# A change to a kernel

A Trainium2 kernel in raw Bass. Each change is traced through the code before it is run; then its result is given, and at the end why.

## The inputs

From the reference program:

~~~python
kernel_name = 'mk_decoder_postln_d2_seqx_r4_166b43'
~~~

The reference program's inputs, by name, type and shape:

~~~text
x: float32 [4, 512, 256]
ctx_768: float32 [4, 1024, 192]
L0_attn_w_attn: float32 [768, 256]
L0_attn_b_attn: float32 [768]
L0_attn_w_proj: float32 [256, 256]
L0_attn_b_proj: float32 [256]
L0_xattn_Wq: float32 [256, 256]
L0_xattn_bq: float32 [256]
L0_xattn_Wk: float32 [256, 192]
L0_xattn_bk: float32 [256]
L0_xattn_Wv: float32 [256, 192]
L0_xattn_bv: float32 [256]
L0_xattn_Wo: float32 [256, 256]
L0_xattn_bo: float32 [256]
L0_ffn_norm_gamma: float32 [256]
L0_ffn_slot_norm_gamma: float32 [256]
L0_ffn_slot_embeds: float32 [8, 128, 256]
L0_ffn_w1: float32 [8, 256, 1024]
L0_ffn_b1: float32 [8, 1024]
L0_ffn_w2: float32 [8, 1024, 256]
L0_ffn_b2: float32 [8, 256]
L1_attn_w_qkv: float32 [256, 768]
L1_attn_w_o: float32 [256, 256]
L1_xattn_wq: float32 [256, 256]
L1_xattn_bq: float32 [256]
L1_xattn_wk: float32 [192, 256]
L1_xattn_bk: float32 [256]
L1_xattn_wv: float32 [192, 256]
L1_xattn_bv: float32 [256]
L1_xattn_wo: float32 [256, 256]
L1_xattn_bo: float32 [256]
L1_ffn_ln1_g: float32 [256]
L1_ffn_ln1_b: float32 [256]
L1_ffn_ln2_g: float32 [256]
L1_ffn_ln2_b: float32 [256]
L1_ffn_Wq: float32 [256, 256]
L1_ffn_bq: float32 [256]
L1_ffn_Wk: float32 [256, 256]
L1_ffn_bk: float32 [256]
L1_ffn_Wv: float32 [256, 256]
L1_ffn_bv: float32 [256]
L1_ffn_Wp: float32 [256, 256]
L1_ffn_bp: float32 [256]
L1_ffn_gate_W: float32 [256, 8]
L1_ffn_gate_b: float32 [8]
L1_ffn_exp_W1: float32 [8, 256, 1024]
L1_ffn_exp_b1: float32 [8, 1024]
L1_ffn_exp_W2: float32 [8, 1024, 256]
L1_ffn_exp_b2: float32 [8, 256]
~~~

## The kernel

This version passes the check below. Parts that the changes do not touch are left out, as marked.

~~~python
from contextlib import ExitStack, contextmanager
from dataclasses import dataclass
import concourse.bass as bass
from concourse import mybir
import numpy as np
F32 = mybir.dt.float32
F32R = mybir.dt.float32r
BF16 = mybir.dt.bfloat16
U32 = mybir.dt.uint32
ALU = mybir.AluOpType
ACT = mybir.ActivationFunctionType
AX_X = mybir.AxisListType.X
# ... lines 13 to 15 left out
NT = T // P
# ... lines 17 to 28 left out
BANK = 512
# ... lines 30 to 35 left out
class Core:
    def __init__(self, nc, ctx, args, out):
# ... lines 38 to 40 left out
        self.psum = ctx.enter_context(nc.psum_tensor("psum", [P, 8, BANK], F32))
    def sem(self, name):
        sem = self.stage_ctx.enter_context(self.nc.semaphore(name))
        self.stage_sems.append(sem)
# ... lines 45 to 55 left out
    def keep(self, name, shape, dt=F32):
        return self.ctx.enter_context(self.nc.sbuf_tensor(name, shape, dt))
    def dram(self, name, shape, dt=F32):
        return self.nc.dram_tensor(name, shape, dt, kind="Internal").ap()
# ... lines 60 to 127 left out
def stage_norm(c, name, src, tiles, layernorm=False, affine=None, rms=None, keep_tok=None, dstT=None, out=None):
    nc = c.nc
    with ExitStack() as ctx:
        def sb(n, shape, dt=F32):
# ... lines 132 to 142 left out
        rows_ready, turned, evacuated = c.sem(f"{name}_rows_ready"), c.sem(f"{name}_turned"), c.sem(f"{name}_evacuated")
# ... lines 144 to 147 left out
        with nc.Block() as block:
# ... lines 149 to 206 left out
            if dstT is not None:
                @block.tensor
                def _(pe):
# ... lines 210 to 213 left out
                    for t in range(0, tiles, QT):
                        for k in range(DK):
                            u = t // QT * DK + k
                            wait_for(pe, evacuated, u - 7)
# ... lines 218 to 222 left out
            def _(act):
# ... lines 224 to 229 left out
                if rms:
                    if layernorm:
                        act.wait_ge(dve, 3 * tiles + 1)
                    for t in range(tiles):
                        if t >= 2:
                            act.wait_ge(evacuated, t - 1)
                        act.activation(squares[:, t % 2, :], src[:, t, :], ACT.Square,
                                       accum_out=root[:, n, t:t + 1]).then_inc(evacuated, 1)
                    act.wait_ge(evacuated, tiles)
                    act.activation(rstd[:, n, :], root[:, n, :], ACT.Sqrt).then_inc(evacuated, 1)
                    act.wait_ge(evacuated, tiles + 1)
                    act.activation(root[:, n, :], rstd[:, n, :], ACT.Copy).then_inc(rooted, 1)
                    squared = tiles + 1
                if dstT is not None:
                    for u in range(tiles // QT * DK):
                        act.wait_ge(turned, u + 1)
                        act.activation(dstT[:, u % DK, u // DK * SEQ:u // DK * SEQ + SEQ], c.psum[:, u % 8, :],
                                       ACT.Copy).then_inc(evacuated, 1)
                    act.wait_ge(evacuated, squared + tiles // QT * DK)
@staged
def stage_between(c, name, front=None, layernorm=False, affine=None, rms=None, rows_to=None,
                  project=None, out=None, prefetch=()):
    nc, a = c.nc, c.args
    with ExitStack() as ctx:
        def sb(n, shape, dt=F32):
# ... lines 255 to 263 left out
        if front and front[0] == "gather":
            _, share, place, results_dram = front
# ... lines 266 to 275 left out
        def add_jobs(n, what, src, rows_of, tiles, chunk, per):
            split, values = what
            for i, (w, b, dst) in enumerate(split):
                for m in range(DK):
                    jobs.append(("split", src, rows_of, tiles[i][0], tiles[i][1], dst, m, chunk * BANK, per))
            if values:
                for h in range(2):
                    jobs.append(("value", src, rows_of, tiles[-1][0], None, values[1], h, chunk * BANK, per))
        def weight_tiles(n, what, rows_of):
            split, values = what
            tiles = []
            for i, (w, b, _) in enumerate(split):
                tiles.append((sb(f"{n}_w{i}", [rows_of, 2, D]), sb(f"{n}_b{i}", [P, DK])))
                w_loads.append((tiles[-1][0][:, :, :], w.rearrange("(k p) n -> p k n", p=rows_of), False))
                if b is not None:
                    w_loads.append((tiles[-1][1][:, :], b.rearrange("(k p) -> p k", p=P), True))
                else:
                    no_bias.append(tiles[-1][1])
            if values:
                tiles.append((sb(f"{n}_wv", [rows_of, 2, D]), None))
                w_loads.append((tiles[-1][0][:, :, :], values[0].rearrange("(k p) n -> p k n", p=rows_of), False))
# ... lines 297 to 302 left out
        if project:
            held = sb("held", [P, HELD, 2, BANK])
# ... lines 305 to 313 left out
        with nc.Block() as block:
            @block.sync
            def _(sp):
# ... lines 317 to 322 left out
                for u, (kind, _, _, _, _, dst, part, first, per) in enumerate(jobs):
                    sp.wait_ge(bank_read, u + 1)
                    b, at = first // per, first % per
                    if kind == "split":
                        row = b * D + part * P
                        sp.dma_start(dst[:, row:row + P, at:at + BANK].rearrange("a p t -> p a t"),
# ... lines 329 to 344 left out
            def _(pool):
                for tile in no_bias:
                    pool.memset(tile[:, :], 0.0).then_inc(zeroed, 1)
                if front and front[0] == "gather":
                    for t in range(NT):
                        for x in range(2):
                            pool.indirect_dma_start(gathered[:, t, x, :], None, results_dram[:, :],
                                                    bass.IndirectOffsetOnAxis(ap=place[:, x, t:t + 1], axis=0)
                                                    ).then_inc(got[t], 16)
            @block.tensor
            def _(pe):
# ... lines 356 to 371 left out
                def products(first, end):
                    for u in range(first, end):
# ... lines 374 to 376 left out
                        for half in range(1 if kind == "split" else 2):
                            for k in range(2):
                                if kind == "split":
                                    ins = pe.matmul(c.psum[:, bank, :], w[:, k, part * P:(part + 1) * P],
                                                    src[:, k, token:token + BANK], start=k == 0, stop=k == 1)
# ... lines 382 to 439 left out
            def _(v):
# ... lines 441 to 478 left out
                                                       coef[1][:, :], ALU.mult, ALU.add).then_inc(rows_ready, 1)
                    if rms:
                        v.wait_ge(rooted, (n + 1) * (len(passes) + 1))
                        small(v.tensor_scalar(root[:, 1, own], root[:, 1, own], 1e-12, None, ALU.max))
                        small(v.reciprocal(rstd[:, 1, own], root[:, 1, own]))
                        small(v.tensor_scalar(rstd[:, 1, own], rstd[:, 1, own], float(D) ** 0.5, None, ALU.mult))
                        if n == 0:
                            v.wait_ge(coef_in, 16)
                        for t in tiles:
                            v.scalar_tensor_tensor(rows[:, t, :], c.x_tok[:, t, :], rstd[:, 1, t:t + 1], coef[0][:, :],
                                                   ALU.mult, ALU.mult).then_inc(rows_ready, 1)
                def tails(first, end):
                    nonlocal heads
                    for u in range(first, end):
                        kind, _, _, _, b, _, part, _, _ = jobs[u]
                        bank = c.psum[:, JOB_BANK + u % JOB_BANKS, :]
                        if kind == "split":
                            heads += 1
                            v.wait_ge(head_done, heads)
                            v.scalar_tensor_tensor(held[:, u % HELD, 1, :].bitcast(F32R), bank, b[:, part:part + 1],
                                                   held[:, u % HELD, 0, :], ALU.add, ALU.subtract).then_inc(bank_read, 1)
                        else:
                            v.wait_ge(bank_full, u + 1)
                            if u >= HELD:
                                v.wait_ge(stored[u % HELD], base[u % HELD] + 16 * (u // HELD))
                            v.tensor_copy(held[:, u % HELD, 0, :].rearrange("p (g t d) -> p t g d", g=GROUPS, t=2),
                                          bank.rearrange("p (t g d) -> p t g d", t=2, g=GROUPS)).then_inc(bank_read, 1)
                def add_front(n):
                    tiles = range(n * QT, n * QT + QT)
                    if front[0] == "gather":
                        for x in range(2):
                            for t in tiles:
                                if x == 0:
                                    v.wait_ge(got[t], 32)
                                else:
                                    v.wait_ge(halves, t + 1)
                                v.scalar_tensor_tensor(c.x_tok[:, t, :], gathered[:, t, x, :], share[:, t, x:x + 1],
                                                       c.x_tok[:, t, :], ALU.mult, ALU.add
                                                       ).then_inc(added if x else halves, 1)
                        return
                    for t in tiles:
                        v.wait_ge(projected, t + 1)
                        v.tensor_tensor(c.x_tok[:, t, :], c.psum[:, FRONT_BANK + t % 2, 0:D], c.x_tok[:, t, :],
                                        ALU.add).then_inc(added, 1)
                for n in range(CHUNKS + 1):
                    if n < CHUNKS:
                        if front:
                            add_front(n)
                        if normed:
                            norms(n)
                    if project:
                        if n == 0:
                            v.wait_ge(w_in, 16 * len(w_loads))
                            wait_for(v, zeroed, len(no_bias))
                        else:
                            tails(jobs_before[n - 1], jobs_before[n])
NB = 4
HELD = 4
SHARED_BANKS, PV_BANK = (0, 1, 2, 3, 4, 5, 7), 6
SHIFT_STEPS = 6
CREST = CTX_D - P
LEAST = -3.0e38
ROOT_SEED = float(0x5f3759df)
S_KINDS = ("scores", "shift", "oturn", "xturn", "split", "value")
U_KINDS = ("unit", "turn", "oproj")
@dataclass
class Attention:
    name: str
    causal: bool
    query: tuple
    key: tuple
    value: tuple
    output: tuple
    context: bool = False
    projected: bool = False
    norm: bool = True
    affine: tuple = None
    copy_to: object = None
    parts: tuple = None
    @property
    def keys(self):
        return CTX_SEQ if self.context else SEQ
    @property
    def key_tiles(self):
        return self.keys // P
    @property
    def units(self):
        if self.causal:
            return [(p, qt, 0, (qt + 1) * P) for qt in range(QT) for p in range(2)]
        return [(p, qt, k0, BANK) for p in range(2) for qt in range(QT) for k0 in range(0, self.keys, BANK)]
    def width(self, t):
        return SEQ - t * P if self.causal else SEQ
def front_pieces(layer, slot, what):
    if what == "x":
        pieces = [("xturn", slot, k) for k in range(DK)] + [("bias", slot, 0)]
        pieces += [("split", slot, ("q", m, 0)) for m in range(DK)]
        if not layer.context:
            pieces += [("split", slot, ("k", m, 0)) for m in range(DK)]
            pieces += [("value", slot, v) for v in range(QT // 2)]
        return pieces
    if what == "k":
        return [("split", slot, ("k", m, chunk)) for chunk in range(layer.keys // BANK) for m in range(DK)]
    assert what == "v"
    return [("value", slot, v) for v in range(layer.key_tiles // 2)]
def output_pieces(layer, slot, after=None):
    pieces = [("oturn", slot, 0), ("oproj", slot, 0), ("oturn", slot, 1), ("stats", slot, 0), ("oproj", slot, 1)]
    if layer.norm:
        pieces += [("stats", slot, 1), ("aggregate", slot, 0), ("apply", slot, 0)]
    else:
        pieces = [x for x in pieces if x[0] != "stats"]
    if after is not None:
        pieces += [("pre_stats", after, 0), ("pre_aggregate", after, 0), ("pre_invert", after, 0),
                   ("pre_scale", after, 0), ("pre_add", after, 0)]
    return pieces
COST = {"oturn": 450, "xturn": 450, "oproj": 1750, "split": 1750, "value": 1750}
def attention_plan(layers, pieces, contexts):
    slots = [layer for layer in layers for _ in range(BATCH)]
    groups = GROUPS * len(slots)
    plan = []
    def layer_of(n):
        return slots[n // GROUPS]
    def share(stream, done, total):
        while stream and stream[0][1] * total < done * stream[0][2]:
            plan.append(stream.pop(0)[0])
    def stream_of(events):
        whole, at, out = sum(cost for _, cost in events) or 1, 0, []
        for event, cost in events:
            out.append((event, at, whole))
            at += cost
        return out
    def body(n):
        units, own = [], [(x, COST.get(x[0], 300)) for x in pieces.get(n, ())]
        if 0 <= n + 2 < groups:
            units = stream_of([(("unit", n + 2, u), 1) for u in range(len(layer_of(n + 2).units))])
        if n < 0:
            plan.extend(x for x, _ in own)
            if n == -1:
                plan.extend([("augment", 0, 0), ("vload", 2, 0)])
                for k in range(SHIFT_STEPS):
                    plan.append(("chain", 0, k))
                    share(units, k + 1, SHIFT_STEPS)
                plan.append(("shift", 0, 0))
            plan.extend(x[0] for x in units)
            return
        if n == groups:
            last = layer_of(n - 1).key_tiles - 1
            plan.extend([("values", n - 1, last), ("drain", n - 1, 0), ("turn", n - 1, 0)])
            plan.extend(x for x, _ in own)
            return
        layer, own = layer_of(n), stream_of(own)
# ... lines 629 to 634 stand in the diff
                if n + 1 < groups:
                    plan.append(("augment", n + 1, 0))
                if n + 3 < groups:
                    plan.append(("vload", n + 3, 0))
                if NB <= n + 3 < groups:
                    plan.append(("load", n + 3, 0))
            if t == steps - 1 and n + 1 < groups:
# ... lines 642 to 651 stand in the diff
        assert not units and not own
    for n in range(-3, groups + 1):
        for event in contexts.get(n, ()):
            plan.append(event)
        body(n)
    return slots, plan
@staged
def stage_attentions(c, name, layers, pieces, contexts):
    nc, a = c.nc, c.args
    slots, plan = attention_plan(layers, pieces, contexts)
    NGT = GROUPS * len(slots)
    scale = 1.0 / float(HD) ** 0.5
    def layer_of(n):
        return slots[n // GROUPS]
    unit_at, score_at, value_at, held_at, split_at, first_split = {}, {}, {}, {}, {}, {}
    norm_at, pre_at, bias_at, ctx_at = {}, {}, {}, {}
    ring_at = {"S": {}, "U": {}}
    bank_at, users = {}, []
    for event in plan:
        kind, n, x = event
        if kind == "unit":
            unit_at[event] = len(unit_at)
        elif kind == "scores":
            score_at[n, x] = len(score_at)
        elif kind == "values":
            value_at[n, x] = len(value_at)
        elif kind == "apply":
            norm_at[n] = len(norm_at)
        elif kind == "pre_add":
            pre_at[n] = len(pre_at)
        elif kind == "context":
            ctx_at[n] = len(ctx_at)
        elif kind == "bias" and slots[n].output[1] is not None:
            bias_at[n] = len(bias_at)
        if kind in ("split", "value"):
            held_at[event] = len(held_at)
        if kind == "split":
            split_at[event] = len(split_at)
        for ring, kinds in (("S", S_KINDS), ("U", U_KINDS)):
            if kind in kinds:
                for h in range(2 if kind in ("scores", "unit") else 1):
                    ring_at[ring][event, h] = len(ring_at[ring])
                    bank_at[event, h] = len(users)
                    users.append((ring, event, h))
    with ExitStack() as ctx:
        def sb(n, shape, dt=F32):
            return ctx.enter_context(nc.sbuf_tensor(f"{name}_{n}", shape, dt))
        def sem(n):
            return c.sem(f"{name}_{n}")
        most = max(layer.keys for layer in layers)
        KT = most // P
        has_context = any(layer.context for layer in layers)
        has_affine = any(layer.affine for layer in layers)
        qs = [sb(f"q{i}", [P, 2, SEQ], F32R) for i in range(NB)]
        ks = [sb(f"k{i}", [P, 2, most], F32R) for i in range(NB)]
        v_raw = [sb(f"v_raw{i}", [P, KT, GD]) for i in range(2)]
        v_aug = [sb(f"v_aug{i}", [P, KT, GH, 32]) for i in range(2)]
        probs = [sb(f"p{i}", [P, GH, SEQ]) for i in range(2)]
        max_parts = [sb(f"max_parts{i}", [P, 2, 2, QT, most // BANK]) for i in range(2)]
# ... lines 711 to 715 left out
        oT, xT = sb("oT", [P, 2, DK, P]), sb("xT", [P, DK, SEQ])
        held = sb("held", [P, HELD, 2, BANK])
        masked = sb("masked", [P, 2, SEQ])
        whole = [sb(f"whole{i}", [P, BANK]) for i in range(2)]
        stats, mean_var, rstd = sb("stats", [P, QT, 6]), sb("mean_var", [P, QT, 2]), sb("rstd", [P, QT])
        near = sb("near", [P, 3, QT])
        if has_affine:
            pre_stats, pre_mean_var, pre_rstd = sb("pre_stats", [P, QT, 6]), sb("pre_mean_var", [P, QT, 2]), sb("pre_rstd", [P, QT])
            rows = sb("rows", [P, QT, D])
        if has_context:
            ctx_T = [sb(f"ctx_T{i}", [P, 2, CTX_SEQ]) for i in range(2)]
        weights, own_loads, later_loads, blanks, no_bias = {}, [], [], [], []
        for i, layer in enumerate(layers):
            loads = own_loads if i == 0 else later_loads
            def fetch(key, w, padded):
                tile = weights[layer.name, key] = sb(f"{layer.name}_w{key}", [P, DK, D])
                if padded:
                    loads.append((tile[:, 0, :], w[0:P, :], False))
                    loads.append((tile[0:CREST, 1, :], w[P:CTX_D, :], False))
                    blanks.append(tile[CREST:P, 1, :])
                else:
                    loads.append((tile[:, :, :], w.rearrange("(k p) n -> p k n", p=P), False))
            for key, (w, b), padded in (("q", layer.query, False), ("k", layer.key, layer.context)):
                if layer.projected:
                    continue
                fetch(key, w, padded)
                tile = weights[layer.name, "b" + key] = sb(f"{layer.name}_b{key}", [P, DK])
                loads.append((tile[:, :], b.rearrange("(k p) -> p k", p=P), True))
            if not layer.projected:
                fetch("v", layer.value[0], layer.context)
            fetch("o", layer.output[0], False)
            tile = weights[layer.name, "bv"] = sb(f"{layer.name}_bv", [P, D])
            if layer.value[1] is not None:
                loads.append((tile[:, :], layer.value[1].partition_broadcast(P), False))
            else:
                no_bias.append(tile[:, :])
            if layer.output[1] is not None:
                tile = weights[layer.name, "bo"] = sb(f"{layer.name}_bo", [P, D])
                loads.append((tile[:, :], layer.output[1].partition_broadcast(P), False))
            if layer.affine:
                for j, key in enumerate(("gain", "add")):
                    tile = weights[layer.name, key] = sb(f"{layer.name}_{key}", [P, D])
                    loads.append((tile[:, :], layer.affine[j].partition_broadcast(P), False))
        own_in, later_in, cleared = sem("own_in"), sem("later_in"), sem("cleared")
        ctx_in = [sem(f"ctx_in{i}") for i in range(2)]
        stack_in = [sem(f"stack_in{i}") for i in range(NB)]
        v_in = [sem(f"v_in{i}") for i in range(2)]
        stored = [sem(f"stored{i}") for i in range(HELD)]
        augmented = sem("augmented")
        chained, value_done = sem("chained"), sem("value_done")
        drained, normalised = sem("drained"), sem("normalised")
        ring_full = {"S": sem("score_ring_full"), "U": sem("unit_ring_full")}
        ring_read = {"S": sem("score_ring_read"), "U": sem("unit_ring_read")}
        head_done, tail_done, biased = sem("head_done"), sem("tail_done"), sem("biased")
        measured, aggregated, rooted, applied = sem("measured"), sem("aggregated"), sem("rooted"), sem("applied")
        pre_done, pre_inverted, rows_ready, copied = sem("pre_done"), sem("pre_inverted"), sem("rows_ready"), sem("copied")
# ... lines 772 to 779 stand in the diff
            return bank_of(event, h)
        def wait_evacuated(eng, event, h=0):
            ring = ring_of(event)
            eng.wait_ge(ring_read[ring], ring_at[ring][event, h] + 1)
        def evacuated(ins, event):
            ins.then_inc(ring_read[ring_of(event)], 1)
        def filled(ins, event):
            ins.then_inc(ring_full[ring_of(event)], 1)
        def wait_bank(eng, event):
            before = {}
            for h in range(2 if event[0] in ("scores", "unit") else 1):
                at = bank_at[event, h] - len(SHARED_BANKS)
                if at >= 0:
                    ring, *own = users[at]
                    before[ring] = ring_at[ring][tuple(own)] + 1
            for ring, count in before.items():
                eng.wait_ge(ring_read[ring], count)
        def wait_weights(eng, slot):
            if slots[slot] is layers[0]:
                eng.wait_ge(own_in, 16 * len(own_loads))
            else:
                eng.wait_ge(later_in, 16 * len(later_loads))
        def keys_of(n):
            keys = layer_of(n).keys
            return ks[n % NB][:, :, :].rearrange("p i t -> p (i t)")[:, 0:2 * keys].rearrange("p (i t) -> p i t", i=2)
        def pre_norm(slot):
            return slots[slot].affine is not None
        def before_x(slot):
            return slot - BATCH if slot >= BATCH else None
        def x_of(slot):
            return c.x_tok[:, slot % BATCH * QT:(slot % BATCH + 1) * QT, :]
        def jobs_of(slot):
            return [at for event, at in held_at.items() if event[1] == slot]
        with nc.Block() as block:
            @block.sync
            def _(sp):
                def fetch_weights(loads, done):
                    for dst, src, columns in loads:
                        sp.dma_start(dst, src, allow_slow_non_contiguous=columns).then_inc(done, 16)
                if not layers[0].projected:
                    fetch_weights(own_loads, own_in)
                def context(slot):
                    i = ctx_at[slot]
                    first = slot % BATCH * CTX_SEQ
                    if i >= 2:
                        before = [s for s in ctx_at if ctx_at[s] == i - 2][0]
                        sp.wait_ge(ring_full["S"], max(at for (event, _), at in ring_at["S"].items() if event[1] == before and (
                            event[0] == "value" or event[0] == "split" and event[2][0] == "k")) + 1)
                    sp.dma_start(ctx_T[i % 2][:, 0, :], a["ctxT"][0:P, first:first + CTX_SEQ]).then_inc(ctx_in[i % 2], 16)
                    sp.dma_start(ctx_T[i % 2][0:CREST, 1, :], a["ctxT"][P:CTX_D, first:first + CTX_SEQ]
                                 ).then_inc(ctx_in[i % 2], 16)
                def wait_stored(slot):
                    for i in range(HELD):
                        jobs = [at for at in jobs_of(slot) if at % HELD == i]
                        if jobs:
                            sp.wait_ge(stored[i], 16 * (max(jobs) // HELD + 1))
                def load(n):
                    layer, slot = layer_of(n), n // GROUPS
# ... lines 838 to 840 left out
                    if n >= NB:
                        sp.wait_ge(ring_full["S"], ring_at["S"][("scores", n - NB, (layer_of(n - NB).key_tiles - 1, 1)), 1] + 1)
# ... lines 843 to 853 left out
                def load_values(n):
                    layer, slot = layer_of(n), n // GROUPS
# ... lines 856 to 860 left out
                    sp.dma_start(v_raw[n % 2][:, 0:layer.key_tiles, :], v_dram[b * GROUPS + g, :, :, :]).then_inc(v_in[n % 2], 16)
                def store(event):
# ... lines 863 to 865 left out
                    if kind == "split":
# ... lines 867 to 870 left out
                        sp.dma_start(dram[:, row:row + P, chunk * BANK:(chunk + 1) * BANK].rearrange("a p t -> p a t"),
# ... lines 872 to 878 left out
                for event in plan:
# ... lines 880 to 894 left out
            def _(pool):
# ... lines 896 to 904 left out
                def augment(n):
                    layer, g, kt = layer_of(n), n % GROUPS, layer_of(n).key_tiles
# ... lines 907 to 909 left out
                    if n >= 2:
                        pool.wait_ge(value_done, value_at[n - 2, layer_of(n - 2).key_tiles - 1] + 1)
# ... lines 912 to 970 left out
                for event in plan:
# ... lines 972 to 982 left out
            def _(pe):
                def unit(event):
                    _, n, u = event
                    layer, r = layer_of(n), n % NB
# ... lines 987 to 989 left out
                    p, qt, k0, width = layer.units[u]
                    for h in range(2):
                        own = slice(64 * h, 64 * h + 64)
                        ins = pe.matmul(bank_of(event, h)[:, 0:width], qs[r][own, p, qt * P:(qt + 1) * P],
                                        keys_of(n)[own, p, k0:k0 + width], start=True, stop=True)
                        filled(ins, event)
                def scores(event):
                    _, n, (t, p) = event
                    layer, r = layer_of(n), n % NB
# ... lines 999 to 1001 left out
                    q0 = t * P if layer.causal else 0
# ... lines 1003 to 1006 left out
                    if layer.causal:
# ... lines 1008 to 1016 left out
                def values(event):
                    _, n, t = event
                    layer, at = layer_of(n), value_at[n, t]
# ... lines 1020 to 1023 left out
                    q0 = t * P if layer.causal else 0
                    for j in range(GH):
                        ins = pe.matmul(c.psum[32 * j:32 * j + 32, PV_BANK, q0:SEQ], v_aug[n % 2][:, t, j, :],
                                        probs[at % 2][:, j, q0:SEQ], start=t == 0, stop=t == layer.key_tiles - 1)
                    ins.then_inc(value_done, 1)
                def turn(event):
# ... lines 1030 to 1033 left out
                    for qt in range(QT):
                        ins = pe.transpose(bank[:, qt * P:(qt + 1) * P], o_sum[:, qt * P:(qt + 1) * P], c.ident[:, :])
                    filled(ins, event)
                def shift_rows(event):
# ... lines 1038 to 1041 left out
                    for qt in range(QT):
                        ins = pe.matmul(bank[:, qt * P:(qt + 1) * P], shift[:, qt, :], c.ident_bf[:, :], start=True, stop=True)
# ... lines 1044 to 1082 left out
                def product(event):
# ... lines 1084 to 1096 left out
                    if kind == "split":
                        which, m, chunk = part
                        for k in range(DK):
                            ins = pe.matmul(bank, weights[layer.name, which][:, k, m * P:(m + 1) * P],
                                            source[:, k, chunk * BANK:(chunk + 1) * BANK], start=k == 0, stop=k == DK - 1)
# ... lines 1102 to 1108 left out
                for event in plan:
                    kind = event[0]
                    if kind == "unit":
                        unit(event)
                    elif kind == "scores":
                        scores(event)
                    elif kind == "values":
                        values(event)
# ... lines 1117 to 1129 left out
            def _(act):
                def exps(event):
                    _, n, (t, p) = event
                    layer = layer_of(n)
                    tile = value_at[n, t]
                    q0 = t * P if layer.causal else 0
                    if p == 0:
                        wait_for(act, value_done, tile - 1)
                    for h in range(2):
                        bank = wait_full(act, event, h)
                        evacuated(act.activation(probs[tile % 2][:, 2 * h + p, q0:SEQ], bank[:, q0:SEQ], ACT.Exp, scale=scale), event)
                def drain_outputs(event):
                    n = event[1]
                    act.wait_ge(value_done, value_at[n, layer_of(n).key_tiles - 1] + 1)
                    if n:
                        wait_full(act, ("turn", n - 1, 0))
                    act.activation(o_sum[:, :], c.psum[:, PV_BANK, :], ACT.Copy).then_inc(drained, 1)
                def shift_turned(event):
                    bank = wait_full(act, event)
                    evacuated(act.activation(shift_T[event[1] % 2][:, :], bank, ACT.Copy), event)
                def output_turned(event):
                    bank = wait_full(act, event)
                    evacuated(act.activation(oT[:, :, :, :], bank.rearrange("p (t k n) -> p t k n", t=2, k=DK), ACT.Copy), event)
                def rows_turned(event):
                    bank = wait_full(act, event)
                    evacuated(act.activation(xT[:, event[2], :], bank, ACT.Copy), event)
                def head(event):
                    _, slot, (which, m, _) = event
                    at = held_at[event]
                    bank = wait_full(act, event)
                    wait_weights(act, slot)
                    wait_for(act, stored[at % HELD], 16 * (at // HELD))
                    b = weights[slots[slot].name, "b" + which]
                    wait_for(act, tail_done, split_at[event] - 1)
                    act.activation(held[:, at % HELD, 0, :].bitcast(F32R), bank, ACT.Identity, bias=b[:, m:m + 1]
                                   ).then_inc(head_done, 1)
                    evacuated(act.activation(whole[split_at[event] % 2][:, :], bank, ACT.Identity, bias=b[:, m:m + 1]), event)
                def value_rows(event):
                    at = held_at[event]
                    bank = wait_full(act, event)
                    wait_for(act, stored[at % HELD], 16 * (at // HELD))
                    evacuated(act.activation(held[:, at % HELD, 0, :].rearrange("p (g t d) -> p t g d", g=GROUPS, t=2),
                                             bank.rearrange("p (t g d) -> p t g d", t=2, g=GROUPS), ACT.Copy), event)
                for event in plan:
                    kind = event[0]
                    if kind == "scores":
                        exps(event)
                    elif kind == "drain":
                        drain_outputs(event)
                    elif kind == "shift":
                        shift_turned(event)
                    elif kind == "oturn":
                        output_turned(event)
                    elif kind == "xturn":
                        rows_turned(event)
                    elif kind == "split":
                        head(event)
                    elif kind == "value":
                        value_rows(event)
            @block.vector
            def _(v):
                def unit(event):
                    _, n, u = event
                    layer = layer_of(n)
# ... lines 1194 to 1199 stand in the diff
                            done = ring_at["U"][event, h]
                            wait_for(v, ring_read["U"], done - 1)
# ... lines 1202 to 1210 stand in the diff
                    if k == 0:
                        wait_evacuated(v, ("unit", n, len(layer.units) - 1), 1)
                        if n:
                            wait_full(v, ("shift", n - 1, 0))
                    else:
                        v.wait_ge(chained, SHIFT_STEPS * n + k)
                    def row(x):
                        return shift[:, :, :].rearrange("x q (m c) -> x m q c", m=GH)[:, :, :, x]
                    def each(tile):
                        return tile.rearrange("x (m q) -> x m q", m=GH)
                    top = each(row_max[:, :])
                    if k == 0:
                        parts = layer.keys // BANK
                        if parts == 1:
                            ins = v.tensor_copy(top, max_parts[n % 2][:, :, :, :, 0].rearrange("x h p q -> x (h p) q"))
                        else:
                            ins = v.tensor_reduce(row_max[:, :], max_parts[n % 2][:, :, :, :, :].rearrange("x h p q k -> x (h p q) k"),
                                                  axis=AX_X, op=ALU.max)
                    elif k == 1:
                        ins = v.tensor_scalar(row(0), top, -1.0, None, ALU.mult)
                    elif k == 2:
                        ins = v.scalar_tensor_tensor(each(rest[:, 0, :]), top, -1.0, row(0), ALU.mult, ALU.subtract)
                    elif k == 3:
                        ins = v.tensor_copy(row(1), each(rest[:, 0, :]))
                    elif k == 4:
                        ins = v.tensor_tensor(each(rest[:, 1, :]), each(rest[:, 0, :]), row(1), ALU.subtract)
                    else:
                        ins = v.tensor_copy(row(2), each(rest[:, 1, :]))
                    ins.then_inc(chained, 1)
                def normalise(event):
                    n = event[1]
                    slot, g = n // GROUPS, n % GROUPS
                    turned = wait_full(v, event).rearrange("p (a c) -> p a c", c=32)
                    if n:
                        wait_evacuated(v, ("turn", n - 1, 0))
                    v.reciprocal(recip[:, :].unsqueeze(2), turned[:, :, HD:HD + 1]).then_inc(normalised, 1)
                    v.wait_ge(normalised, n + 1)
                    dst = o_tok[slot % 2][:, :, g * GD:(g + 1) * GD].rearrange("p q (j d) -> p q j d", d=HD)
                    ins = v.tensor_tensor(dst, turned[:, :, 0:HD].rearrange("p (q j) d -> p q j d", j=GH),
                                          recip[:, :].rearrange("p (q j) -> p q j", j=GH).unsqueeze(3)
                                          .to_broadcast([P, QT, GH, HD]), ALU.mult)
                    evacuated(ins, event)
                def output_added(event):
                    _, slot, half = event
                    bank = wait_full(v, event)
                    if slot in bias_at:
                        v.wait_ge(biased, QT * (bias_at[slot] + 1))
                    own = x_of(slot)[:, 2 * half:2 * half + 2, :]
                    ins = v.tensor_tensor(own, bank.rearrange("p (t d) -> p t d", t=2), own, ALU.add)
                    evacuated(ins, event)
                def statistics(event):
                    _, slot, half = event
                    wait_evacuated(v, ("oproj", slot, half))
                    if half == 0 and norm_at[slot]:
                        v.wait_ge(aggregated, QT * norm_at[slot])
# ... lines 1266 to 1305 left out
                for event in plan:
                    kind = event[0]
                    if kind == "unit":
                        unit(event)
# ... lines 1310 to 1322 left out
def stage_experts(c, name, w1, b1, w2, b2, tokens_of, eo):
    nc = c.nc
    with ExitStack() as ctx:
        def sb(n, shape, dt=F32):
# ... lines 1327 to 1331 left out
        hidden = sb("hidden", [P, HM, BANK])
# ... lines 1333 to 1336 left out
        tiles = BANK // P
# ... lines 1338 to 1416 left out
def stage_soft_routes(c, h_tok, slot_T, slots_T, combine):
    nc = c.nc
    with ExitStack() as ctx:
        def sb(n, shape, dt=F32):
# ... lines 1421 to 1430 left out
        probs = sb("probs", [P, DEEP, 2, BANK])
        dispatch = sb("dispatch", [P, QT, EXPERTS * SLOTS])
        logits = sb("logits", [P, EXPERTS, SEQ])
        low, total, inverse = sb("low", [P, len(soft)]), sb("total", [P, len(soft)]), sb("inverse", [P, len(soft)])
        s_full, s_low, s_exp, s_inverse = sem("full"), sem("low"), sem("exp"), sem("inverse")
        s_scaled, s_turned, s_out, s_slots = sem("scaled"), sem("turned"), sem("out"), sem("slots")
        s_kept = sem("kept")
        def banks(i):
# ... lines 1439 to 1446 left out
        with nc.Block() as block:
            @block.tensor
            def _(pe):
                def fill(i):
# ... lines 1451 to 1462 left out
                    for h in range(banks(i)):
# ... lines 1464 to 1468 left out
                        elif kind == "combine":
                            for q in range(BANK // P):
                                ins = pe.transpose(bank[:, q * P:(q + 1) * P],
                                                   logits[:, h * (BANK // P) + q, n * P:(n + 1) * P], c.ident[:, :])
                        else:
                            for q in range(QT):
                                ins = pe.matmul(bank, h_tok[:, b * QT + q, n * P:(n + 1) * P],
                                                dispatch[:, q, h * BANK:(h + 1) * BANK], start=q == 0, stop=q == QT - 1)
                    ins.then_inc(s_full, 1)
                def turn(i):
# ... lines 1479 to 1481 left out
                    for h in range(banks(i)):
                        for q in range(BANK // P):
# ... lines 1484 to 1494 left out
            def _(v):
                def lows(i):
# ... lines 1497 to 1504 left out
                    v.tensor_reduce(low[:, n:n + 1], scores_of(i), axis=mybir.AxisListType.XY, op=ALU.max,
                                    negate=True).then_inc(s_low, 1)
                def scale(i):
# ... lines 1508 to 1511 left out
                    own = probs[:, n % DEEP, 0:banks(i), :]
# ... lines 1513 to 1519 left out
            def _(act):
                def exps(i):
# ... lines 1522 to 1524 left out
                    act.activation(probs[:, n % DEEP, 0:banks(i), :], scores_of(i),
                                   ACT.Exp, bias=low[:, n:n + 1], accum_out=total[:, n:n + 1]).then_inc(s_exp, 1)
# ... lines 1527 to 1551 left out
def token_moe(c, block_in, after, rows_dram, rows_filled, fills):
    nc, a = c.nc, c.args
    results_dram = c.dram("expert_results", (TILES * P, D))
    with ExitStack() as ctx:
        def keep(n, shape, dt=F32):
# ... lines 1557 to 1561 left out
        share = keep("share", [P, NT, 2])
# ... lines 1563 to 1568 left out
        with ExitStack() as inner:
# ... lines 1570 to 1577 left out
            stage_gate(c, gate_w, gate_b, down_b, gate_in, share, place, expert_of, block_in, c.rows,
                       rows_dram, rows_filled, prefetch=down_loads)
            stage_routed_experts(c, up, up_in, down, down_in, expert_of, rows_dram, results_dram)
        stage_between(c, "last", front=("gather", share, place, results_dram), **after)
@staged
def stage_routed_experts(c, up, up_in, down, down_in, expert_of, rows_dram, results_dram):
    nc, a = c.nc, c.args
    HALVES = HID // BANK
    PER = BANK // P
    X_BANK, UP_BANK, TURN_BANK, DOWN_BANK = 0, 1, 3, 5
    with ExitStack() as ctx:
        def sb(n, shape, dt=F32):
# ... lines 1590 to 1619 left out
        with nc.Block() as block:
# ... lines 1621 to 1640 left out
            def _(pe):
                def body(s, pair):
# ... lines 1643 to 1650 left out
                    if at := tile_at(s, pair, 1):
# ... lines 1652 to 1654 left out
                        for h in range(HALVES):
                            wait_for(pe, raw_read, (t - 1) * HALVES + h + 1)
                            for k in range(DK):
                                ins = pe.matmul(c.psum[:, UP_BANK + h, :], rows_T[r][:, k, :],
                                                up[:, bass.ds(e, 1), k, h * BANK:(h + 1) * BANK].rearrange("p o n -> p (o n)"),
# ... lines 1660 to 1692 left out
            def _(v):
                def body(s, pair):
# ... lines 1695 to 1700 left out
                    if at := tile_at(s, pair, 1):
                        t, r, _ = at
                        wait_for(v, h_turned, (t - 1) * HALVES)
                        for h in range(HALVES):
                            v.wait_ge(up_full, t * HALVES + h + 1)
                            v.tensor_copy(raw[r][:, h * BANK:(h + 1) * BANK], c.psum[:, UP_BANK + h, :]).then_inc(raw_read, 1)
# ... lines 1707 to 1727 left out
def stage_gate(c, gate_w, gate_b, down_b, gate_in, share, place, expert_of, block_in, h_tok, rows_dram,
# ... lines 1729 to 1731 left out
    with ExitStack() as ctx:
        def sb(n, shape, dt=F32):
# ... lines 1734 to 1743 left out
        both = sb("both", [P, NT, E], BF16)
        earlier = sb("earlier", [P, NT + 1, E], BF16)
# ... lines 1746 to 1757 left out
        with nc.Block() as block:
# ... lines 1759 to 1763 left out
            def _(pool):
# ... lines 1765 to 1776 left out
                for t in range(NT):
                    for x in range(2):
                        pool.indirect_dma_start(rows_dram[:, :], bass.IndirectOffsetOnAxis(ap=place[:, x, t:t + 1], axis=0),
# ... lines 1780 to 1814 left out
            def _(v):
# ... lines 1816 to 1834 left out
                step(v.reciprocal(share[:, :, 0], lead[:, :]))
                step(v.tensor_tensor(share[:, :, 1], ratio[:, :], share[:, :, 0], ALU.mult))
# ... lines 1837 to 1850 left out
                step(v.tensor_reduce(tiles_of[:, :], over[:, :, :], axis=AX_X, op=ALU.add))
                step(v.scalar_tensor_tensor(part[:, :, :], less[:, :, :], 0.0,
                                            tiles_of[:, :].unsqueeze(1).to_broadcast([P, E, E]), ALU.is_ge, ALU.mult))
                step(v.tensor_reduce(last[:, :], part[:, :, :], axis=AX_X, op=ALU.add))
# ... lines 1855 to 1858 left out
                for x in range(2):
                    step(v.tensor_tensor(picked[:, :, :], pick[:, x, :, :], rank_at[:, :, :], ALU.mult))
                    step(v.tensor_reduce(place_f[:, x, :], picked[:, :, :], axis=AX_X, op=ALU.add))
# ... lines 1862 to 1864 left out
                step(v.tensor_reduce(owner[:, :], past[:, :, :], axis=AX_X, op=ALU.add))
                step(v.tensor_scalar(expert_of[:, :], owner[:, :], float(E - 1), None, ALU.min), wait=False)
                for x in range(2):
                    step(v.tensor_tensor(pick[:, x, :, :], pick[:, x, :, :], share[:, :, x:x + 1].to_broadcast([P, NT, E]),
# ... lines 1869 to 1943 left out
TURNED_COLUMNS = ("L0_attn_w_attn", "L0_attn_b_attn", "L1_attn_w_qkv") + tuple(
# ... lines 1945 to 1947 left out
def by_groups(a, turn_rows):
# ... lines 1949 to 1952 left out
    return np.concatenate([others, own], axis=-1)
# ... lines 1954 to 1956 left out
def by_heads(a, blocks):
    own, rest = a[..., :blocks * D], a[..., blocks * D:]
    own = own.reshape(own.shape[:-1] + (-1, 2, HD)).swapaxes(-2, -1).reshape(own.shape)
    return np.concatenate([own, rest], axis=-1)
# ... lines 1961 to 1984 left out
~~~

## The check

Each version is built for the chip and then run in the instruction-level simulator with its race detector on. The run must end, and the outputs must be finite and agree with the reference within bounds. A version can fail by a data race, a semaphore race, a deadlock, NaN or inf, wrong values, a read of memory that it has not written, or a refusal by the build. The simulator fills memory that was never written with NaN and refuses most reads of bytes that still belong to an earlier tile.

## Change 1, to the kernel above

~~~diff
--- before.py
+++ after.py
@@ -629,6 +629,11 @@
         steps = layer.key_tiles
         for t in range(steps):
             plan.append(("scores", n, (t, 0)))
+            share(units, 2 * t + 1, 2 * steps)
+            if t:
+                plan.append(("values", n, t - 1))
+            elif n:
+                plan.extend([("values", n - 1, layer_of(n - 1).key_tiles - 1), ("drain", n - 1, 0)])
             if t == 1:
                 if n:
                     plan.append(("turn", n - 1, 0))
@@ -642,10 +647,6 @@
                 plan.append(("shift", n + 1, 0))
             plan.append(("scores", n, (t, 1)))
             share(units, 2 * t + 2, 2 * steps)
-            if t:
-                plan.append(("values", n, t - 1))
-            elif n:
-                plan.extend([("values", n - 1, layer_of(n - 1).key_tiles - 1), ("drain", n - 1, 0)])
             if n + 1 < groups and t < 3:
                 plan.extend([("chain", n + 1, 2 * t), ("chain", n + 1, 2 * t + 1)])
             share(own, t + 1, steps)
@@ -772,8 +773,11 @@
         CLEARED = len(blanks) + len(no_bias) + 3 + 2 * has_context
         def ring_of(event):
             return "S" if event[0] in S_KINDS else "U"
+        def bank_number(event, h=0):
+            banks = [SHARED_BANKS[bank_at[event, i] % len(SHARED_BANKS)] for i in range(2 if event[0] == "unit" else h + 1)]
+            return sorted(banks)[h] if event[0] == "unit" else banks[h]
         def bank_of(event, h=0):
-            return c.psum[:, SHARED_BANKS[bank_at[event, h] % len(SHARED_BANKS)], :]
+            return c.psum[:, bank_number(event, h), :]
         def wait_full(eng, event, h=0):
             ring = ring_of(event)
             eng.wait_ge(ring_full[ring], ring_at[ring][event, h] + 1)
@@ -1194,6 +1198,12 @@
                     p, qt, k0, width = layer.units[u]
                     if u == 0 and n >= 2:
                         v.wait_ge(chained, SHIFT_STEPS * (n - 2) + 1)
+                    if not layer.causal:
+                        wait_full(v, event, 1)
+                        low, high = bank_number(event, 0), bank_number(event, 1)
+                        v.reduce_max(max_parts[n % 2][:, :, p, qt, k0 // BANK:k0 // BANK + 1],
+                                     c.psum[:, low:high + 1:high - low, 0:width], axis=AX_X).then_inc(ring_read["U"], 2)
+                        return
                     for h in range(2):
                         bank = wait_full(v, event, h)
                         if layer.causal:
@@ -1202,9 +1212,6 @@
                             evacuated(v.tensor_tensor_reduce(masked[:, done % 2, 0:width], bank[:, 0:width], c.mask_qk[:, SEQ - width:SEQ],
                                                              1.0, LEAST, ALU.add, ALU.max,
                                                              max_parts[n % 2][:, h, p, qt, 0:1]), event)
-                            continue
-                        evacuated(v.reduce_max(max_parts[n % 2][:, h, p, qt, k0 // BANK:k0 // BANK + 1], bank[:, 0:width],
-                                               axis=AX_X), event)
                 def chain(event):
                     _, n, k = event
                     layer = layer_of(n)
~~~

### Trace

1. The hunks, in order.
- Hunks 1 and 2 (`attention_plan`): an extra `share(units, 2 * t + 1, 2 * steps)` is called after `("scores", n, (t, 0))`. The `values`/`drain` block moves from behind `("scores", n, (t, 1))` to in front of it. This touches the plan order, and so `bank_at`, `ring_at`, `probs`, `PV_BANK` and `value_done`.
- Hunk 3: the new `bank_number` sorts the two banks of every `unit` event, and `bank_of` uses it. This touches the seven shared PSUM banks.
- Hunk 4: for non-causal layers, one `v.reduce_max` reads both banks of a unit and adds 2 to `ring_read["U"]`.
- Hunk 5: the non-causal reduction in the `h` loop goes, and causal units keep their two instructions.

2. Plan order: can the moved `values` wait on something later? At t = 0, n = 1 the plan has scores(1,(0,0)), some units, values(0,last), drain(0), then scores(1,(0,1)). The probabilities of tile `last` come from scores(0,(last,0)) and (last,1), both earlier in the plan. At t = 1 the order is scores(1,(1,0)), units, values(1,0), turn(0), and both halves of tile 0 are again earlier. The overwrite guard in `exps` is `wait_for(act, value_done, tile - 1)` at p = 0. For tile 2 it needs one finished values event, values(1,0) being planned before scores(1,(1,1)) and so before scores(1,(2,0)). The order stays acyclic.

3. Drain: it waits for `value_at[n, last] + 1`, which is issued just before it, and for `("turn", n - 1, 0)`, which sits at t = 1 of the previous group and is earlier. The guard of values(n,0) against the drain is in left-out lines 1020 to 1023. In the plan, drain(n-1) still precedes values(n,0), so that wait, if written by drain count, can be met.

4. Extra `share`: its thresholds 2t+1 and 2t+2 over 2·steps rise monotonically, and the last trip reaches 2·steps, so `units` still empties for the assertion. A unit moved earlier within a group still precedes the chain that uses it, which waits through `wait_evacuated` on the last unit.

5. Operand check for the merged reduction. The bank pairs are (0,1), (1,2), (2,3), (3,4), (4,5), (5,7) and the wrapped (7,0), sorted to (0,7). The slice `low:high + 1:high - low` gives 5:8:2 → 5, 7 and 0:8:7 → 0, 7, so exactly two banks are selected. The input is [P, 2, width] and the output is `max_parts[..][:, :, p, qt, k:k+1]`, [P, 2, 1], the same trailing 1 as the old [P, 1] output. The Trainium skill's advanced page says one instruction may read several PSUM banks on this chip. The input is one tensor, so the single-PSUM-input limit is kept.

6. Counts for the merged form: `wait_full(v, event, 1)` asks for the second fill, and PE matmuls complete in issue order, so the first is covered. The add of 2 arrives after both banks are read. A later user that waits for `ring_at[event, 0] + 1` therefore passes only when both reads are over. Swapping the banks inside a non-causal unit is safe.

7. Does the same hold for causal units? `bank_number` tests only `event[0] == "unit"`, so it sorts them too. They keep two instructions: h = 0 reads `bank_of(event, 0)` and adds 1, then h = 1 reads `bank_of(event, 1)` and adds 1. `wait_bank` was not altered: it finds the earlier user as `users[bank_at[event, h] - 7]` and waits for that user's own `ring_at + 1`. It identifies banks by allotted position, not by the sorted number.

8. Run a stretch of consecutive causal units, starting for illustration at user index 0, where the ring index equals the user index.
- Unit 3 has indices 6 and 7, allotted to positions 6 and 0, which are banks 7 and 0. Sorted, h = 0 (index 6) uses bank 0 and h = 1 (index 7) uses bank 7.
- The vector engine reads bank 0 and `ring_read["U"]` becomes 7. It then reads bank 7, and the count becomes 8.
- Unit 6 has indices 12 and 13, positions 5 and 6, banks 5 and 7. Its `wait_bank` looks at `users[5]` (count 6) and `users[6]` (count 7), and the dictionary keeps 7.
- So PE passes at 7 and its h = 1 matmul writes bank 7. Count 7 says only that bank 0 was read. The read of bank 7 ends at count 8.

9. Does any other PE wait cover count 8? Unit 4 (8, 9) waits for count 3, and unit 5 (10, 11) for count 5. The loads awaited in a unit (left-out lines 987 to 989) concern q and k, not this bank. The `unit` loop has no other printed wait. Nothing printed orders the matmul into bank 7 after the `tensor_tensor_reduce` out of it.

10. Does such a stretch occur? A causal layer has `QT` × 2 units per group; with QT = 4 (a 512-wide bank over 128) that is 8 units, or 16 indices. `body(-2)` appends the units of group 0 in one run with `plan.extend(x[0] for x in units)`. The start may be shifted by pieces. Seven successive units pass through every residue modulo 7, so one wraps in each run. Three units later the hazard appears if the run still goes on. Otherwise the user at index +7 may be a score or a single, and it still waits only for the first half's count unless another DVE wait intervenes. Many groups repeat this with other phases. Whether `causal` is set in the calls is in left-out lines, but the branch and `c.mask_qk` serve it and the program is a decoder.

11. The mirrored half: index 14 (position 0) waits for `users[7]`, count 8, while bank 0 was free at 7. That side is merely late. The fault lies only in the bank of the wrapped h = 0 allotment.

12. Weighing: the plan move and the merged reduction close. The causal wrap leaves a matmul write to bank 7 unordered with a vector read of that bank, which is both a data race and a PSUM bank conflict. Wrong maxima could follow, but the race is met first. The forecast is that the race detector stops on PSUM bank 7 between PE and the vector engine. The residual doubt is whether a causal layer is in use and whether hidden waits happen to cover every wrap.

Verdict before the run: it fails with a data race (chance of passing: 12 in 100).

### Result

The version failed with a data race.

~~~text
PsumBankConflict: PSUM bank conflict (core 0): PE WRITE(psum) and the earlier DVE READ(psum) both use PSUM bank 7, partitions 0-31, and nothing orders them: the earlier instruction is DVE instruction #20 and engine PE is only synchronized with DVE instructions through #19.
Prior Instruction I-9923 : DVE TENSOR_TENSOR_REDUCE_ADD_MAX wait:S[first_unit_ring_read]>=4 out=[dt.float32@first_masked_set+512:[[1024, 128], [1, 256]], dt.float32@first_max_parts0_set+18:[[32, 128], [1, 1]]] in=[dt.float32@psum_set+3584:[[4096, 128], [1, 256]], dt.float32@mask_qk_set+256:[[512, 128], [1, 256]], -300000000000000000000000000000000000000, 1] isa_opcode=174 verify=True op_name=TENSOR_TENSOR_REDUCE_ADD_MAX rd1_en=True subdim=0 shape=CustomDveShape.TTSS imm2=0.0 row=1 perf_max=0 stateful=False 
Current Instruction I-1619 :  PE Matmult out=[dt.float32@psum_set+3584:[[4096, 128], [1, 384]]] in=[dt.float32r@first_k0_set+131584:[[2048, 64], [1, 384]], dt.float32r@first_q0_set+66304:[[1024, 64], [1, 128]]] start_tensor_calc=True stop_tensor_calc=True tile_size=(64, 128) tile_position=(64, 0)  update:S[first_unit_ring_full]++1
~~~

## Trying a fix

Step 8 found it. PE's bank-7 write (width 384) needs first_unit_ring_read at 6 but gets 5; DVE instruction #20, the causal h = 1 read at psum_set+3584, waits for 4 and makes it 6. Only merged reads need sorted banks, so bank_number must sort non-causal units alone.

~~~diff
--- before.py
+++ after.py
@@ -776,5 +776,5 @@
         def bank_number(event, h=0):
             banks = [SHARED_BANKS[bank_at[event, i] % len(SHARED_BANKS)] for i in range(2 if event[0] == "unit" else h + 1)]
-            return sorted(banks)[h] if event[0] == "unit" else banks[h]
+            return sorted(banks)[h] if event[0] == "unit" and not layer_of(event[1]).causal else banks[h]
         def bank_of(event, h=0):
             return c.psum[:, bank_number(event, h), :]
~~~

Causal halves return to their allotted banks, so each count in wait_bank again names the read of the bank to be overwritten. Non-causal units stay sorted, and their single add of 2 covers both reads. PE and the vector engine share bank_number, so they agree. The risks left are faults the early stop hid: the merged two-bank read, its increment of 2, and the moved values and drain against left-out waits. The trace closes these on printed code, so passing is likely. Chance of passing: 87 in 100.

The patched version passed the check.

The pass confirms that unsorted causal units end the conflict; the patched version was not run on a chip. The patch cures the fault, adds no order and gives up no part of the change. "The trace closes these on printed code" is too strong: step 3 leaves the drain guard to left-out lines. No run tested the merged read or the moved `values` block alone. The printed code shows no other place to mend.

## Why change 1 failed

A count in `ring_read` frees a bank only if the read of that bank is over by that count: it was done by the half that takes the count or by an earlier one. `wait_bank` takes the count from the allotment order, so a unit that releases its halves one by one must read its banks in that order, unless the next user's wait reaches the later count.

Before the change, plain `bank_of` kept that mapping for every unit.

On hardware the two accesses could overlap: the Trainium skill's PSUM page says that a TensorE write and a VectorE read of one bank and quadrant at the same time raise `PSUM_COLLISION`, and that colliding readers mostly get wrong data.

The trace in hindsight. The forecast was right. Steps 7 and 8 decided it. The start in step 8 was only illustrative; the reported pair is units 2 and 5 rather than 3 and 6, three units apart as traced.

Step 2 is false in "For tile 2 it needs one finished values event, values(1,0)": `tile` is the global `value_at`. With four key tiles, group 1's tile 2 is 6, so it needs five events, values(1,0) being the fifth. Its conclusion stands.

Step 11 is false in "waits for `users[7]`, count 8": index 14 belongs to unit 7, whose second half finds `users[8]`, and the dictionary keeps 9.

Step 10 is too broad in "it still waits only for the first half's count": a score whose first half stands at index +7 has its second half at +8, so `wait_bank` keeps the second half's count and covers the read. Its conclusion that the hazard occurs stands.

Step 9 rested on left-out lines for the loads. The result settles step 12's doubts about a causal layer and hidden waits. The patched version's pass agrees with steps 5 and 6, which kept the sorted merged read for non-causal units.

To carry over. When a change reorders which bank each half of a paired PSUM user takes, recompute which count marks each bank as read, and compare it with the unchanged wait of the next user. Do this for every branch that uses the mapping, at the wrap, including branches that still release the halves one by one.
